# Tridiagonalisation: the panel-correction coefficients for wide trailing matrices, moved from per-tile matmuls to Vector tile sums and one matmul

A Trainium2 kernel in raw Bass, reviewed for correctness before it was run.

## The reference

~~~python
import numpy as np
import jax
import jax.numpy as jnp
def _softmax(x, axis=-1):
    return jax.nn.softmax(x, axis=axis)
def _gelu(x):
    return jax.nn.gelu(x, approximate=True)
def _silu(x):
    return jax.nn.silu(x)
def _sigmoid(x):
    return jax.nn.sigmoid(x)
def _layernorm(x, axis=-1, eps=1e-05):
    m = jnp.mean(x, axis=axis, keepdims=True)
    v = jnp.var(x, axis=axis, keepdims=True)
    return (x - m) / jnp.sqrt(v + eps)
def _scatter_add(tgt, idx, src, axis=0):
    return tgt.at[idx].add(src)
def _segment_sum(src, seg, n):
    return jax.ops.segment_sum(src, seg, n)
kernel_name = 'mk_adj_preln_d4_adj_r2_a49517'
def setup_inputs(seed: int=0):
    np.random.seed(seed)
    _w = jnp.asarray
    def _rec_inputs():
        import jax
        import jax.numpy as jnp
        _gk = jax.random.key(seed)
        x = -0.0003929 + 0.9999 * jax.random.normal(jax.random.fold_in(_gk, 1), (8, 1024, 128), jnp.float32)
        _w = (1.0 + jnp.arange(1024, dtype=jnp.float32)) ** (-0.5)
        _w = _w / _w.mean()
        _pij = jnp.clip(0.0078125 * _w[:, None] * _w[None, :], 0.0, 1.0)
        _a = jax.random.uniform(jax.random.fold_in(_gk, 2), (1024, 1024)) < _pij
        _a = jnp.logical_or(_a, jnp.swapaxes(_a, -1, -2))
        _a = jnp.logical_or(_a, jnp.eye(1024, dtype=bool))
        _af = _a.astype(jnp.float32)
        _af = _af * jax.random.uniform(jax.random.fold_in(_gk, 3), (1024, 1024), jnp.float32, 0.05, 1)
        adj = _af
        return (x, adj)
    x, adj = _rec_inputs()
    def _L0_gnn_setup():
        import jax, jax.numpy as jnp
        import numpy as np
        EPS = 1e-05
        def _batchnorm(x, gamma, beta):
            mu = jnp.mean(x, axis=0)
            var = jnp.var(x, axis=0)
            return (x - mu) * jax.lax.rsqrt(var + EPS) * gamma + beta
        key = jax.random.key(seed)
        ks = jax.random.split(key, 4)
        b, n, d, h, o = (32, 1024, 128, 256, 128)
        features = jax.random.normal(ks[0], (b, n, d), dtype=jnp.float32)
        A = jax.random.uniform(ks[1], (n, n), dtype=jnp.float32)
        lim1 = float(np.sqrt(6.0 / (d + h)))
        W1 = jax.random.uniform(ks[2], (h, d), minval=-lim1, maxval=lim1, dtype=jnp.float32)
        b1 = jnp.zeros((h,), jnp.float32)
        lim2 = float(np.sqrt(6.0 / (h + o)))
        W2 = jax.random.uniform(ks[3], (o, h), minval=-lim2, maxval=lim2, dtype=jnp.float32)
        b2 = jnp.zeros((o,), jnp.float32)
        g1 = jnp.ones((h,), jnp.float32)
        be1 = jnp.zeros((h,), jnp.float32)
        g2 = jnp.ones((o,), jnp.float32)
        be2 = jnp.zeros((o,), jnp.float32)
        return {'features': features, 'A': A, 'W1': W1, 'b1': b1, 'g1': g1, 'be1': be1, 'W2': W2, 'b2': b2, 'g2': g2, 'be2': be2}
    _L0_gnn_all = _L0_gnn_setup()
    _L0_gnn_in = {k: v for k, v in _L0_gnn_all.items() if k in ('W1', 'b1', 'g1', 'be1', 'W2', 'b2', 'g2', 'be2')}
    del _L0_gnn_all
    def _L1_gnn_setup():
        import jax, jax.numpy as jnp
        import numpy as np
        B, N, C, D = (8, 1024, 128, 128)
        NEG = -1e+16
        key = jax.random.key(seed)
        k1, k2, k3, k4, k5 = jax.random.split(key, 5)
        inputs = jax.random.normal(k1, (B, N, C), dtype=jnp.float32)
        graph = jax.random.bernoulli(k2, 0.5, (N, N)).astype(jnp.float32)
        W = jax.random.normal(k3, (C, D), dtype=jnp.float32) * (1.0 / np.sqrt(C))
        b_lin = jax.random.normal(k4, (D,), dtype=jnp.float32) * 0.02
        b = jax.random.normal(k5, (D,), dtype=jnp.float32)
        return {'inputs': inputs, 'graph': graph, 'W': W, 'b_lin': b_lin, 'b': b}
    _L1_gnn_all = _L1_gnn_setup()
    _L1_gnn_in = {k: v for k, v in _L1_gnn_all.items() if k in ('W', 'b_lin', 'b')}
    del _L1_gnn_all
    def _L2_gnn_setup():
        import jax, jax.numpy as jnp
        import numpy as np
        B, N, D_IN, HID, D_OUT = (64, 512, 128, 128, 128)
        key = jax.random.key(seed)
        kf, ka, kw1, kw2 = jax.random.split(key, 4)
        features = jax.random.normal(kf, (B, N, D_IN), dtype=jnp.float32)
        A = jax.random.uniform(ka, (N, N), dtype=jnp.float32)
        A = 0.5 * (A + A.T)
        lim1 = float(np.sqrt(6.0 / (D_IN + HID)))
        lim2 = float(np.sqrt(6.0 / (HID + D_OUT)))
        W1 = jax.random.uniform(kw1, (D_IN, HID), minval=-lim1, maxval=lim1, dtype=jnp.float32)
        b1 = jnp.zeros((HID,), jnp.float32)
        W2 = jax.random.uniform(kw2, (HID, D_OUT), minval=-lim2, maxval=lim2, dtype=jnp.float32)
        b2 = jnp.zeros((D_OUT,), jnp.float32)
        return {'features': features, 'A': A, 'W1': W1, 'b1': b1, 'W2': W2, 'b2': b2}
    _L2_gnn_all = _L2_gnn_setup()
    _L2_gnn_in = {k: v for k, v in _L2_gnn_all.items() if k in ('W1', 'b1', 'W2', 'b2')}
    del _L2_gnn_all
    def _L3_gnn_setup():
        import jax, jax.numpy as jnp
        import numpy as np
        ALPHA = 0.2
        key = jax.random.key(seed)
        k1, k2, k3, k4 = jax.random.split(key, 4)
        B, N, Fin, Fout = (8, 1024, 128, 128)
        h = jax.random.normal(k1, (B, N, Fin), dtype=jnp.float32)
        adj = jax.random.randint(k2, (N, N), 0, 2).astype(jnp.float32)
        adj = jnp.maximum(adj, jnp.eye(N, dtype=jnp.float32))
        def xavier(k, shape, gain=1.414):
            fan_in, fan_out = (shape[0], shape[1])
            a = gain * np.sqrt(6.0 / (fan_in + fan_out))
            return jax.random.uniform(k, shape, dtype=jnp.float32, minval=-a, maxval=a)
        W = xavier(k3, (Fin, Fout))
        a = xavier(k4, (2 * Fout, 1))
        return {'h': h, 'adj_matrix': adj, 'W': W, 'a': a}
    _L3_gnn_all = _L3_gnn_setup()
    _L3_gnn_in = {k: v for k, v in _L3_gnn_all.items() if k in ('W', 'a')}
    del _L3_gnn_all
    return {'x': x, 'adj': adj, 'L0_gnn_W1': _L0_gnn_in['W1'], 'L0_gnn_b1': _L0_gnn_in['b1'], 'L0_gnn_g1': _L0_gnn_in['g1'], 'L0_gnn_be1': _L0_gnn_in['be1'], 'L0_gnn_W2': _L0_gnn_in['W2'], 'L0_gnn_b2': _L0_gnn_in['b2'], 'L0_gnn_g2': _L0_gnn_in['g2'], 'L0_gnn_be2': _L0_gnn_in['be2'], 'L1_gnn_W': _L1_gnn_in['W'], 'L1_gnn_b_lin': _L1_gnn_in['b_lin'], 'L1_gnn_b': _L1_gnn_in['b'], 'L2_gnn_W1': _L2_gnn_in['W1'], 'L2_gnn_b1': _L2_gnn_in['b1'], 'L2_gnn_W2': _L2_gnn_in['W2'], 'L2_gnn_b2': _L2_gnn_in['b2'], 'L3_gnn_W': _L3_gnn_in['W'], 'L3_gnn_a': _L3_gnn_in['a']}
def reference(x, adj, L0_gnn_W1, L0_gnn_b1, L0_gnn_g1, L0_gnn_be1, L0_gnn_W2, L0_gnn_b2, L0_gnn_g2, L0_gnn_be2, L1_gnn_W, L1_gnn_b_lin, L1_gnn_b, L2_gnn_W1, L2_gnn_b1, L2_gnn_W2, L2_gnn_b2, L3_gnn_W, L3_gnn_a):
    import jax
    import jax.numpy as jnp
    def _L0_gnn_ref(features, A, W1, b1, g1, be1, W2, b2, g2, be2):
        import jax, jax.numpy as jnp
        import numpy as np
        EPS = 1e-05
        def _batchnorm(x, gamma, beta):
            mu = jnp.mean(x, axis=0)
            var = jnp.var(x, axis=0)
            return (x - mu) * jax.lax.rsqrt(var + EPS) * gamma + beta
        b, n, d = features.shape
        A_norm = A + jnp.eye(n, dtype=A.dtype)
        deg = jnp.sum(A_norm, axis=0) + jnp.sum(A_norm, axis=1) - jnp.diagonal(A_norm)
        dinv = jax.lax.rsqrt(deg)
        A_hat = A_norm * dinv[:, None] * dinv[None, :]
        agg = jnp.einsum('nm,bmd->bnd', A_hat, features)
        x = agg.reshape(-1, d)
        h = jax.nn.relu(_batchnorm(x @ W1.T + b1, g1, be1))
        out = h @ W2.T + b2
        out = _batchnorm(out, g2, be2)
        return out.reshape(b, n, -1)
    def _L1_gnn_ref(inputs, graph, W, b_lin, b):
        import jax, jax.numpy as jnp
        import numpy as np
        B, N, C, D = (8, 1024, 128, 128)
        NEG = -1e+16
        h = jnp.einsum('bnc,cd->bnd', inputs, W) + b_lin
        scores = jnp.einsum('bnd,bmd->bnm', h, h) * graph[None, :, :]
        scores = jnp.where(scores == 0.0, NEG, scores)
        attention = jax.nn.softmax(scores, axis=2)
        return jnp.einsum('bnm,bmd->bnd', attention, h) + b
    def _L2_gnn_ref(features, A, W1, b1, W2, b2):
        import jax, jax.numpy as jnp
        import numpy as np
        B, N, D_IN, HID, D_OUT = (64, 512, 128, 128, 128)
        deg = jnp.sum(A, axis=0) + jnp.sum(A, axis=1) - jnp.diagonal(A)
        d_inv_sqrt = jnp.where(deg > 0, jax.lax.rsqrt(deg), 0.0)
        L = jnp.diag(deg) - A
        L_norm = d_inv_sqrt[:, None] * L * d_inv_sqrt[None, :]
        _, U = jnp.linalg.eigh(L_norm)
        agg = jnp.einsum('mn,bnd->bmd', U.T, features)
        h = jax.nn.relu(agg @ W1 + b1)
        out = h @ W2 + b2
        return jnp.einsum('nm,bmd->bnd', U, out)
    def _L3_gnn_ref(h, adj_matrix, W, a):
        import jax, jax.numpy as jnp
        import numpy as np
        ALPHA = 0.2
        Fout = W.shape[1]
        Wh = jnp.einsum('bnf,fo->bno', h, W)
        a1, a2 = (a[:Fout, 0], a[Fout:, 0])
        s1 = Wh @ a1
        s2 = Wh @ a2
        e = s1[:, :, None] + s2[:, None, :]
        e = jnp.where(e >= 0, e, ALPHA * e)
        e = jnp.where(adj_matrix[None] == 0, -jnp.inf, e)
        attention = jax.nn.softmax(e, axis=-1)
        h_prime = jnp.einsum('bij,bjo->bio', attention, Wh)
        return h_prime
    h = jnp.maximum(_layernorm(x, axis=-1), 0.0)
    x = x + _L0_gnn_ref(h, adj, L0_gnn_W1, L0_gnn_b1, L0_gnn_g1, L0_gnn_be1, L0_gnn_W2, L0_gnn_b2, L0_gnn_g2, L0_gnn_be2)
    h = jnp.maximum(_layernorm(x, axis=-1), 0.0)
    x = x + _L1_gnn_ref(h, adj, L1_gnn_W, L1_gnn_b_lin, L1_gnn_b)
    h = jnp.maximum(_layernorm(x, axis=-1), 0.0)
    x = x + _L2_gnn_ref(h, adj, L2_gnn_W1, L2_gnn_b1, L2_gnn_W2, L2_gnn_b2)
    h = jnp.maximum(_layernorm(x, axis=-1), 0.0)
    x = x + _L3_gnn_ref(h, adj, L3_gnn_W, L3_gnn_a)
    return x
_drawn_inputs = setup_inputs
def setup_inputs(seed=0):
    import zlib
    import numpy as np
    out = dict(_drawn_inputs(seed))
    spreads = {'L0_gnn_b1': (0.0, 0.8),
     'L0_gnn_g1': (1.0, 0.2),
     'L0_gnn_be1': (0.0, 0.1),
     'L0_gnn_b2': (0.0, 0.8),
     'L0_gnn_g2': (1.0, 0.2),
     'L0_gnn_be2': (0.0, 0.1),
     'L2_gnn_b1': (0.0, 0.1),
     'L2_gnn_b2': (0.0, 0.1)}
    factors = {'L1_gnn_b_lin': 4.829}
    for name, (base, spread) in spreads.items():
        noise = np.random.default_rng([zlib.crc32(name.encode()), seed]).standard_normal(out[name].shape)
        drawn = base * np.exp(spread * noise) if base else spread * noise
        out[name] = jnp.asarray(drawn.astype(out[name].dtype))
    for name, factor in factors.items():
        out[name] = (out[name] * factor).astype(out[name].dtype)
    return out
~~~

## The kernel before

This version passed the check below.

Parts that the change does not touch are left out, as marked.

~~~python
from contextlib import ExitStack, contextmanager
import concourse.bass as bass
from concourse import mybir
ALU = mybir.AluOpType
ACT = mybir.ActivationFunctionType
F32 = mybir.dt.float32
BF16 = mybir.dt.bfloat16
AX_X = mybir.AxisListType.X
P = 128
N = 1024
NT = N // P
RETIRED = []
@contextmanager
def semaphore(nc, name):
    handle = nc.alloc_semaphore(name=name)
    yield handle
    RETIRED.append(handle)
def recycle_semaphores(nc):
    nc.clear_and_free_semaphores(list(RETIRED))
    RETIRED.clear()
    nc.all_engine_barrier()
def load_adjacency(nc, S, adj, tag="0"):
    with semaphore(nc, "adj_loaded" + tag) as adj_loaded, nc.Block() as block:
# ... lines 24 to 29 left out
def build_constants(nc, S):
    with semaphore(nc, "filled") as filled, semaphore(nc, "selected") as selected, nc.Block() as block:
        @block.gpsimd
        def _(pool):
            nc.gpsimd.memset(S["ident"][:, :], 0.0).then_inc(filled, 1)
            nc.gpsimd.memset(S["ones"][:, :], 1.0).then_inc(filled, 1)
            pool.wait_ge(filled, 2)
            nc.gpsimd.affine_select(out=S["ident"][:, :], in_=S["ident"][:, :], compare_op=ALU.not_equal, fill=1.0,
# ... lines 38 to 41 left out
def clear_reflectors(nc, S):
    with semaphore(nc, "v_cleared") as v_cleared, nc.Block() as block:
# ... lines 44 to 47 left out
def build_laplacian(nc, S, gcn=False):
    A, L, ident = S["adj"], S["L"], S["ident"]
    with ExitStack() as ctx:
        tag = "g" if gcn else "l"
        sem = lambda n: ctx.enter_context(semaphore(nc, tag + n))
        turned = [ctx.enter_context(nc.psum_tensor(f"{tag}lap_turned{k}", [P, 2, 512], F32)) for k in range(2)]
        drow = ctx.enter_context(nc.psum_tensor(tag + "lap_drow", [P, 2, 512], F32))
        st = ctx.enter_context(nc.sbuf_tensor(tag + "lap_stat", [P, 12, NT], F32))
        junk = ctx.enter_context(nc.sbuf_tensor(tag + "lap_junk", [P, N], F32))
        dg = ctx.enter_context(nc.sbuf_tensor(tag + "lap_diag", [P, NT, P], F32))
# ... lines 58 to 128 left out
NB_P = 32
PADC = 5 * NB_P + 16
XC = N + 5 * NB_P + 1
FILL = {6: 8, 5: 10, 4: 10, 3: 10}
def tridiagonalise(nc, S):
    A, V, ident, ones = S["L"], S["V"], S["ident"], S["ones"]
    dB, eB, hinv = S["dB"], S["eB"], S["hinv"]
    with ExitStack() as ctx:
        sem = lambda n: ctx.enter_context(semaphore(nc, "tri_" + n))
        sb = lambda n, s, d=F32: ctx.enter_context(nc.sbuf_tensor("tri_" + n, s, d))
        ps = lambda n, s: ctx.enter_context(nc.psum_tensor("tri_" + n, s, F32))
        xm = sb("xm", [P, NT]); vm = sb("vm", [P, NT]); x2 = sb("x2", [P, NT]); x3 = sb("x3", [P, NT])
        gx = sb("gx", [P, NT]); fB = sb("fB", [P, NT]); nB = sb("nB", [P, NT]); Bc = sb("Bc", [P, NT]); sM = sb("sM", [P, NT])
        Cf = sb("Cf", [P, NT]); vmc = sb("vmc", [P, NT]); zh = sb("zh", [P, NT]); q1 = sb("q1", [P, NT])
        rowsum = sb("rowsum", [P, NT]); corr = sb("corr", [P, NT]); t1 = sb("t1", [P, NT]); qa = sb("qa", [P, NT]); q = sb("q", [P, NT])
        zS = sb("zS", [P, NB_P, NT]); BnS = sb("BnS", [P, NB_P, NT]); part = sb("part", [P, 1]); kp = sb("kp", [P, 1]); mu = sb("mu", [P, 1]); tiny = sb("tiny", [P, 1])
        sg = sb("sg", [P, 1]); rt = sb("rt", [P, 1]); S2 = sb("S2", [P, 1]); one_half = sb("one_half", [P, 2]); fl = sb("fl", [P, NB_P]); s4 = sb("s4", [P, NB_P, 2])
        pair = sb("pair", [P, NB_P, 2]); inv = sb("inv", [P, 2])
        prodb = sb("prodb", [P, NT * 2 * NB_P]); prodc = sb("prodc", [P, NT * 2 * NB_P]); tr = sb("tr", [P, NT * 32])
        Cw = sb("Cw", [P, NT, NB_P]); Hw = sb("Hw", [P, NB_P, NT]); Mw = sb("Mw", [P, NB_P, NT]); hot2 = sb("hot2", [P, NB_P]); half_M = sb("half_M", [P, NB_P, NT])
        eS = sb("eS", [P, NB_P]); tauS = sb("tauS", [P, NB_P]); dS = sb("dS", [P, NB_P]); dq = sb("dq", [P, NB_P]); kS = sb("kS", [P, NB_P]); DS = sb("DS", [P, N])
        low = sb("low", [P, P]); half = sb("half", [P, P])
        PTa, PTb = (S["Y"][:, k, :] for k in range(2))
        ybank = ps("y", [P, 512]); rbank = ps("r", [P, 512]); kbank = ps("k", [P, 512]); pbank = ps("p", [P, 512])
        ring = [ps(f"ring{k}", [P, 512]) for k in range(4)]
        y = ybank[:, 0:NT * 32]; rows = lambda s: rbank[:, 0:2 * s]; coefs = lambda s: ring[0][:, 0:2 * s]; sigma = ring[1][:, 0:1]; c_sum = ring[2][:, 0:1]
        pivot = lambda s: pbank[:, 2 * s:2 * s + 2]
        kappa = lambda s: kbank[:, s:s + 1]
        sigma_v = kbank[:, NB_P:NB_P + 1]
        names = ("x_ready", "norm_part", "norm_ready", "pivot_ready", "root_ready", "rows_ready", "coefs_ready", "mv_ready", "xm_ready", "inv_ready", "s4_ready",
                 "sM_ready", "vm_ready", "v_ready", "w_ready", "kappa_part", "kappa_ready", "z_ready", "c_ready", "Bn_ready", "pool_step", "chain",
                 "fl_ready", "Cf_ready", "sum_ready", "gx_ready", "t_ready", "vmc_ready", "zh_ready", "norm_again")
        handles = tuple(sem(n) for n in names)
        (x_ready, norm_part, norm_ready, pivot_ready, root_ready, rows_ready, coefs_ready, mv_ready, xm_ready, inv_ready, s4_ready,
         sM_ready, vm_ready, v_ready, w_ready, kappa_part, kappa_ready, z_ready, c_ready, Bn_ready, pool_step, chain,
         fl_ready, Cf_ready, sum_ready, gx_ready, t_ready, vmc_ready, zh_ready, norm_again) = handles
        numbers = sorted(h.num for h in handles)
        starts = [i for i, v in enumerate(numbers) if i == 0 or numbers[i - 1] != v - 1]
        step_ranges = [range(numbers[i], numbers[j - 1] + 1) for i, j in zip(starts, starts[1:] + [len(numbers)])]
        panel_done, saved, window_ready, turned, turned_copied, prod_ready, updated, start_ready, low_ready, last_ready, tables_ready, first_part, first_norm, first_root, last_norm = map(
            sem, ("panel_done", "saved", "window_ready", "turned", "turned_copied", "prod_ready", "updated", "start_ready", "low_ready", "last_ready", "tables_ready", "first_part", "first_norm", "first_root", "last_norm"))
        block = ctx.enter_context(nc.Block())
        LP = P // NB_P
        bodies = [(b, p, 1, 1 if b == p == 0 else 0, NB_P - 1 if (b, p) == (NT - 1, LP - 1) else NB_P) for b in range(NT) for p in range(LP)]
        last_body = len(bodies) - 1
        few = lambda T: T <= 2
        norm_first = lambda T: T <= 3
        idle = lambda T: FILL.get(T, 0)
        def chunks(b):
            T = NT - b
            return [(m, c0, min(512, T * P - c0)) for m in range(T) for c0 in range(0, T * P, 512)]
        per_chunks = [len(chunks(bd[0])) if k != last_body else 0 for k, bd in enumerate(bodies)]
        count = [bd[2] for bd in bodies]
        chunks_before = [sum(per_chunks[i] * count[i] for i in range(k)) for k in range(len(bodies))]
# ... lines 183 to 189 left out
        def _(pool):
# ... lines 191 to 199 left out
            for k, (b, it0, cnt, s0, s1) in enumerate(bodies):
                T = NT - b
                for it in range(cnt):
                    pool.wait_ge(window_ready, it + (panels_before[k] + 1))
                    for s in range(s0, s1):
# ... lines 205 to 209 left out
                        if few(T):
                            pool.wait_ge(fl_ready, r + 1)
                            nc.gpsimd.tensor_scalar(fB[:, b:NT], half_M[:, s, 0:T], fl[:, s:s + 1], None, ALU.mult).then_inc(pool_step, 1)
                            pool.wait_ge(pool_step, 3 * r + 1)
                            nc.gpsimd.tensor_tensor(nB[:, b:NT], fB[:, b:NT], half_M[:, s, 0:T], ALU.subtract).then_inc(pool_step, 1)
                            if s:
                                pool.wait_ge(sum_ready, r + 1 if s0 else r)
                                nc.gpsimd.tensor_tensor(col, Cw[:, b:NT, s], rowsum[:, b:NT], ALU.add).then_inc(Bn_ready, 1)
                                pool.wait_ge(Bn_ready, r + 1 if s0 else r)
# ... lines 219 to 228 left out
                        nc.gpsimd.tensor_tensor(A[:, b:NT, N + s:N + s + 4 * NB_P + 1:2 * NB_P], vm[:, b:NT].unsqueeze(2).broadcast_to([P, T, 3]),
                                                Hw[:, s, 0:T].unsqueeze(2).broadcast_to([P, T, 3]), ALU.add).then_inc(v_ready, 1)
        @block.tensor
        def _(pe):
            def four(out, lhsT, rhs, start=True, stop=True):
                for g in range(4):
                    last = nc.tensor.matmul(out[32 * g:32 * g + 32, :], lhsT, rhs, start=start, stop=stop)
                return last
            def first_step(k):
# ... lines 238 to 240 left out
                four(pivot(s), Hw[:, s, 0:1].broadcast_to([P, 32]), A[:, b, XC - 1:XC + 1])
                four(sigma_v, ones[:, 0:32], part[:, :]).then_inc(first_norm, 1)
            def rows_updated(k, t):
                if k == 0:
# ... lines 245 to 248 left out
            for k, (b, it0, cnt, s0, s1) in enumerate(bodies):
                T = NT - b
                for it in range(cnt):
# ... lines 252 to 254 left out
                    for s in range(s0, s1):
# ... lines 256 to 266 left out
                        if r:
                            pe.wait_ge(x_ready, r)
                            four(pivot(s), hot, A[:, b, XC - 1:XC + 1]).then_inc(pivot_ready, 1)
                        first = T if T <= 2 else 1
                        if not few(T):
                            for t in range(first):
                                product(t)
                        if r:
                            pe.wait_ge(norm_part, r)
                            four(sigma, ones[:, 0:32], part[:, :]).then_inc(norm_ready, 1)
                        if few(T):
                            if r:
                                four(sigma_v, ones[:, 0:32], part[:, :]).then_inc(norm_again, 1)
                            for t in range(first):
                                product(t)
                        if s:
                            if r:
                                pe.wait_ge(w_ready, r)
                            four(rows(s), hot, w_v(b, s)).then_inc(rows_ready, 1)
                            for t in range(T):
                                last = four(coefs(s), A[:, b + t, XC:XC + 1].broadcast_to([P, 32]), w_v(b + t, s), start=(t == 0), stop=(t == T - 1))
                            last.then_inc(coefs_ready, 1)
                        for t in range(first, T):
                            product(t)
                        for _ in range(idle(T)):
                            nc.tensor.matmul(ring[3][:, 0:P], S["ident16"][:, :], S["ident16"][:, :], start=True, stop=True)
                        if few(T):
                            pe.wait_ge(t_ready, r + 1)
                            pe.wait_ge(gx_ready, r + 1)
                            tm = t1 if s else tr[:, 0:NT * 32].rearrange("p (t m) -> p t m", m=32)[:, :, 0]
                            t0 = b if s else 0
                            for t in range(T):
                                last = four(kappa(s), gx[:, b + t:b + t + 1].broadcast_to([P, 32]), tm[:, t0 + t:t0 + t + 1], start=(t == 0), stop=(t == T - 1))
                            last.then_inc(kappa_ready, 1)
                            pe.wait_ge(zh_ready, r + 1)
                            for t in range(T):
                                four(c_sum, gx[:, b + t:b + t + 1].broadcast_to([P, 32]), zh[:, b + t:b + t + 1], start=(t == 0), stop=False)
                        else:
                            pe.wait_ge(kappa_part, r + 1)
                            four(kappa(s), half[:, 0:32], kp[:, :]).then_inc(kappa_ready, 1)
                            four(c_sum, half[:, 0:32], kp[:, :], stop=False)
                        pe.wait_ge(z_ready, r + 1)
                        four(c_sum, hot2[:, s:s + 1].broadcast_to([P, 32]), zS[:, s, 0:1], start=False).then_inc(c_ready, 1)
                    if k == last_body:
                        continue
                    pe.wait_ge(w_ready, s1 - s0)
                    for f in range(2):
                        for t in range(T):
# ... lines 315 to 326 left out
            S_ = bodies[last_body][4] - bodies[last_body][3]
            pe.wait_ge(w_ready, S_)
            pe.wait_ge(x_ready, S_)
            four(rows(NB_P - 1), Hw[:, NB_P - 1, 0:1].broadcast_to([P, 32]), w_v(NT - 1, NB_P - 1)).then_inc(rows_ready, 1)
            pe.wait_ge(last_ready, 4)
            four(sigma, ones[:, 0:32], part[:, :]).then_inc(last_norm, 1)
            for c in range(2):
                last = nc.tensor.matmul(ring[2 + c][:, :], ones[:, :], DS[:, c * 512:(c + 1) * 512], start=True, stop=True)
            last.then_inc(last_norm, 1)
        @block.scalar
        def _(act):
# ... lines 338 to 348 left out
            for k, (b, it0, cnt, s0, s1) in enumerate(bodies):
                T = NT - b
                for it in range(cnt):
# ... lines 352 to 357 left out
                    act.wait_ge(updated, it * per_chunks[k] + (chunks_before[k] + 1))
                    nc.scalar.activation(Cw[:, b:NT, :], A[:, b:NT, bass.ds(i0, NB_P)], ACT.Copy).then_inc(window_ready, 1)
                    for s in range(s0, s1):
                        r = s - s0
# ... lines 362 to 367 left out
                        else:
                            if r == 0:
                                act.wait_ge(window_ready, pn + 1)
                            act.wait_ge(fl_ready, r + 1)
                            nc.scalar.activation(Cf[:, b:NT], Cw[:, b:NT, s], ACT.Copy, scale=fl[:, s:s + 1]).then_inc(Cf_ready, 1)
                        act.wait_ge(inv_ready, r + 1)
                        act.wait_ge(xm_ready, r + 1)
                        nc.scalar.activation(vm[:, b:NT], xm[:, b:NT], ACT.Copy, scale=inv[:, 1:2]).then_inc(vm_ready, 1)
                        if few(T):
                            act.wait_ge(s4_ready, r + 1)
                            act.wait_ge(vm_ready, r + 1)
                            nc.scalar.activation(vmc[:, b:NT], vm[:, b:NT], ACT.Copy, scale=s4[:, s, 1:2]).then_inc(vmc_ready, 1)
                            tm = t1[:, b:NT] if s else tr[:, 0:T * 32].rearrange("p (t m) -> p t m", m=32)[:, :, 0]
                            act.wait_ge(t_ready, r + 1)
                            nc.scalar.activation(zh[:, b:NT], tm, ACT.Copy, scale=s4[:, s, 1:2]).then_inc(zh_ready, 1)
                    W = s1 - s0
                    j0 = i0 + (s0 - 1)
                    if k != last_body:
                        act.wait_ge(w_ready, W)
                        tables(k + 1)
                        act.wait_ge(turned, pn * 2 + 1)
# ... lines 389 to 399 left out
        def _(dve):
            V_ = nc.vector
# ... lines 402 to 412 left out
            dve.wait_ge(saved, 1)
            V_.tensor_tensor(A[:, 0, XC:XC + 1], A[:, 0, XC:XC + 1], low[:, 0:1], ALU.mult).then_inc(updated, 1)
            links = 0
            def mark(ins):
# ... lines 417 to 422 left out
            def norm(b, ready):
                X = xcol(b)
                V_.tensor_tensor_reduce(out=x2[:, b:NT], in0=X, in1=X, scale=1.0, scalar=0.0, op0=ALU.mult, op1=ALU.add,
                                        accum_out=part[:, 0:1]).then_inc(ready, 1)
            def first_pair(k):
# ... lines 428 to 435 left out
                if few(NT - b):
                    ins.then_inc(fl_ready, 1)
                elif s:
                    mark(ins)
# ... lines 440 to 449 left out
            for k, (b, it0, cnt, s0, s1) in enumerate(bodies):
                T = NT - b
                act_t = slice(b, NT)
                for it in range(cnt):
# ... lines 454 to 456 left out
                    for s in range(s0, s1):
                        r = s - s0
                        X = xcol(b); H_ = Hw[:, s, 0:T]; z = zS[:, s, 0:T]
# ... lines 460 to 464 left out
                        if few(T):
                            pre = r + 1 if s0 else r
                            if r:
                                dve.wait_ge(pivot_ready, r)
                                k_sg = mark(V_.tensor_scalar(sg[:, :], pivot(s)[:, 1:2], 0.0, -0.5, ALU.is_ge, ALU.add))
                                dve.wait_ge(norm_again, r)
                                V_.tensor_scalar(f1, pivot(s)[:, 1:2], pivot(s)[:, 1:2], sigma_v, ALU.mult, ALU.is_lt).then_inc(fl_ready, 1)
                                dve.wait_ge(root_ready, r)
                                kk = mark(V_.reciprocal(rt[:, :], mu[:, :]))
# ... lines 474 to 478 left out
                                if s:
                                    dve.wait_ge(coefs_ready, pre)
                                    k_c = mark(V_.tensor_tensor(c3(prodc), v_w(b)[:, :, :, 0:s], spread(coefs(s)), ALU.mult))
                                after(kk)
                                after(k_sg)
                                kk = mark(V_.scalar_tensor_tensor(out=pair[:, s, :], in0=S2[:, :].broadcast_to([P, 2]), scalar=sg[:, :], in1=pivot(s), op0=ALU.mult, op1=ALU.add))
                                if s:
                                    after(k_b)
                                    V_.tensor_reduce(rowsum[:, act_t], c3(prodb), mybir.AxisListType.XY, ALU.add).then_inc(sum_ready, 1)
                                    after(k_c)
                                    k_c = mark(V_.tensor_reduce(corr[:, act_t], c3(prodc), mybir.AxisListType.XY, ALU.add))
# ... lines 490 to 495 left out
                            else:
                                ins.then_inc(t_ready, 1)
                            dve.wait_ge(inv_ready, r + 1)
                            V_.scalar_tensor_tensor(out=gx[:, act_t], in0=X, scalar=inv[:, 0:1], in1=H_, op0=ALU.mult, op1=ALU.add).then_inc(gx_ready, 1)
                            if s:
                                after(k_t)
                                after(k_c)
                                V_.tensor_tensor(tm, trc, corr[:, act_t], ALU.add).then_inc(t_ready, 1)
                            dve.wait_ge(fl_ready, r + 1)
                            V_.scalar_tensor_tensor(out=s4[:, s, :], in0=one_half[:, :], scalar=inv[:, 0:1], in1=f1.broadcast_to([P, 2]), op0=ALU.mult, op1=ALU.mult).then_inc(s4_ready, 1)
                            dve.wait_ge(t_ready, r + 1)
                            kk = mark(V_.tensor_tensor(qa[:, act_t], tm, Mw[:, s, 0:T], ALU.mult))
                            dve.wait_ge(Cf_ready, r + 1)
                            if s:
                                dve.wait_ge(sum_ready, pre)
                                k_f = mark(V_.scalar_tensor_tensor(out=q1[:, act_t], in0=rowsum[:, act_t], scalar=f1, in1=Cf[:, act_t], op0=ALU.mult, op1=ALU.add))
                                colf = q1[:, act_t]
# ... lines 513 to 521 left out
                            dve.wait_ge(kappa_ready, r + 1)
                            dve.wait_ge(vmc_ready, r + 1)
                            after(kk)
                            V_.scalar_tensor_tensor(out=X, in0=vmc[:, act_t], scalar=kappa(s), in1=q[:, act_t], op0=ALU.mult, op1=ALU.subtract).then_inc(x_ready, 1)
                            if s + 1 < s1:
                                dve.wait_ge(x_ready, r + 1)
# ... lines 528 to 530 left out
                            V_.scalar_tensor_tensor(out=wcol(b, s), in0=vcol(b, s).unsqueeze(2).broadcast_to([P, T, 2]), scalar=c_sum, in1=z.unsqueeze(2).broadcast_to([P, T, 2]),
                                                    op0=ALU.mult, op1=ALU.subtract).then_inc(w_ready, 1)
                        else:
                            if r:
                                if not norm_first(T):
                                    dve.wait_ge(x_ready, r)
                                    norm(b, norm_part)
                                dve.wait_ge(pivot_ready, r)
                                k_sg = mark(V_.tensor_scalar(sg[:, :], pivot(s)[:, 1:2], 0.0, -0.5, ALU.is_ge, ALU.add))
                                dve.wait_ge(root_ready, r)
                                kk = mark(V_.reciprocal(rt[:, :], mu[:, :]))
                            if s:
                                dve.wait_ge(rows_ready, r + 1 if s0 else r)
                                k_b = mark(V_.tensor_tensor(c3(prodb), v_w(b)[:, :, :, 0:s], spread(rows(s)), ALU.mult))
# ... lines 545 to 548 left out
                            if s:
                                after(k_b)
                                k_b = mark(V_.tensor_reduce(rowsum[:, act_t], c3(prodb), mybir.AxisListType.XY, ALU.add))
                            if r:
                                after(kk)
                                kk = mark(V_.scalar_tensor_tensor(out=pair[:, s, :], in0=S2[:, :].broadcast_to([P, 2]), scalar=sg[:, :], in1=pivot(s), op0=ALU.mult, op1=ALU.add))
                            if s:
                                dve.wait_ge(coefs_ready, r + 1 if s0 else r)
                                k_c = mark(V_.tensor_tensor(c3(prodc), v_w(b)[:, :, :, 0:s], spread(coefs(s)), ALU.mult))
                            if r:
                                after(kk)
                                V_.reciprocal(inv[:, :], pair[:, s, :]).then_inc(inv_ready, 1)
                            if s:
                                after(k_b)
                                V_.tensor_tensor(BnS[:, s, 0:T], Cw[:, act_t, s], rowsum[:, act_t], ALU.add).then_inc(Bn_ready, 1)
                                after(k_c)
                                k_c = mark(V_.tensor_reduce(corr[:, act_t], c3(prodc), mybir.AxisListType.XY, ALU.add))
                            dve.wait_ge(inv_ready, r + 1)
                            if not s:
                                dve.wait_ge(Bn_ready, r + 1)
                            V_.tensor_scalar(c4, inv[:, 0:1], f1, None, ALU.mult).then_inc(s4_ready, 1)
                            k_t = mark(V_.scalar_tensor_tensor(out=gx[:, act_t], in0=X, scalar=inv[:, 0:1], in1=H_, op0=ALU.mult, op1=ALU.add))
                            dve.wait_ge(mv_ready, r + 1)
                            k_t = mark(V_.transpose(tr[:, 0:T * 32], y[:, 0:T * 32]))
                            after(k_t)
                            if s:
                                k_t = mark(V_.tensor_tensor(tm, trc, corr[:, act_t], ALU.add))
                                after(k_t)
                            dve.wait_ge(s4_ready, r + 1)
# ... lines 578 to 581 left out
                            dve.wait_ge(pool_step, 3 * r + 3)
                            V_.scalar_tensor_tensor(out=z, in0=tm, scalar=c4, in1=fB[:, act_t], op0=ALU.mult, op1=ALU.add).then_inc(z_ready, 1)
                            after(kk)
                            kk = mark(V_.tensor_tensor(q[:, act_t], qa[:, act_t], Bc[:, act_t], ALU.add))
                            dve.wait_ge(kappa_ready, r + 1)
                            dve.wait_ge(vm_ready, r + 1)
                            after(kk)
                            V_.scalar_tensor_tensor(out=X, in0=vm[:, act_t], scalar=kappa(s), in1=q[:, act_t], op0=ALU.mult, op1=ALU.subtract).then_inc(x_ready, 1)
                            if norm_first(T) and s + 1 < s1:
                                dve.wait_ge(x_ready, r + 1)
# ... lines 592 to 594 left out
                            V_.scalar_tensor_tensor(out=wcol(b, s), in0=vcol(b, s).unsqueeze(2).broadcast_to([P, T, 2]), scalar=c_sum, in1=z.unsqueeze(2).broadcast_to([P, T, 2]),
                                                    op0=ALU.mult, op1=ALU.subtract).then_inc(w_ready, 1)
                    if k != last_body:
                        dve.wait_ge(x_ready, s1 - s0)
# ... lines 599 to 634 left out
            L_ = NB_P - 1
            c3 = prodb[:, 0:2 * L_].rearrange("p (f s) -> p f s", f=2)
            dve.wait_ge(rows_ready, L_)
            dve.wait_ge(x_ready, L_)
            dve.wait_ge(w_ready, L_)
            dve.wait_ge(saved, 4 * sum(count) + 1)
            V_.tensor_tensor(c3, v_w(b)[:, 0, :, 0:L_], rows(L_).rearrange("p (f s) -> p f s", f=2), ALU.mult).then_inc(last_ready, 1)
            dve.wait_ge(last_ready, 1)
            V_.tensor_reduce(rowsum[:, b:NT], c3, mybir.AxisListType.XY, ALU.add).then_inc(last_ready, 1)
            dve.wait_ge(last_ready, 2)
            V_.tensor_tensor(DS[:, N - 1:N], Cw[:, b, NB_P - 1:NB_P], rowsum[:, b:NT], ALU.add).then_inc(last_ready, 1)
            V_.scalar_tensor_tensor(out=part[:, 0:1], in0=A[:, b, XC:XC + 1], scalar=2.0, in1=ident[:, P - 1:P], op0=ALU.mult, op1=ALU.mult)
            dve.wait_ge(last_ready, 3)
# ... lines 648 to 654 left out
EPS = 1e-5
NB = 8
D = 128
GR = NB * NT
def flat(ap):
    return ap.rearrange("p a c -> p (a c)")
def norm_relu(nc, S, tag):
    x, h = S["x"], S["h"]
    with ExitStack() as ctx:
        sem = lambda n: ctx.enter_context(semaphore(nc, f"ln{tag}_" + n))
        sb = lambda n, s: ctx.enter_context(nc.sbuf_tensor(f"ln{tag}_" + n, s, F32))
# ... lines 666 to 681 left out
        def _(dve):
            V = nc.vector
# ... lines 684 to 690 left out
            def square_sum(b):
                dve.wait_ge(squared, b + 1)
                V.reduce_sum(ss[:, b * NT:(b + 1) * NT], sq[:, b % 2, :, :], axis=AX_X).then_inc(summed, 1)
            for b in range(NB):
                g = slice(b * NT, (b + 1) * NT)
# ... lines 696 to 711 left out
def load_rows(nc, S, x):
    with semaphore(nc, "x_loaded") as x_loaded, nc.Block() as block:
# ... lines 714 to 718 left out
def store_rows(nc, S, out):
    with semaphore(nc, "out_stored") as out_stored, nc.Block() as block:
# ... lines 721 to 725 left out
def gcn_layer(nc, S, prm):
    x, h, aT = S["x"], S["h"], S["aT"]
    F2, CH, NC = 2, 512, 2 * NB
    with ExitStack() as ctx:
        sem = lambda n: ctx.enter_context(semaphore(nc, "gcn_" + n))
        sb = lambda n, s: ctx.enter_context(nc.sbuf_tensor("gcn_" + n, s, F32))
# ... lines 732 to 736 left out
        psA = [ctx.enter_context(nc.psum_tensor(f"gcn_psA{k}", [P, CH], F32)) for k in range(2)]
        psZ = [ctx.enter_context(nc.psum_tensor(f"gcn_psZ{k}", [P, CH], F32)) for k in range(4)]
        psT = [ctx.enter_context(nc.psum_tensor(f"gcn_psT{k}", [P, 4, P], F32)) for k in range(2)]
# ... lines 740 to 760 left out
        def _(pe):
            pe.wait_ge(loaded, 176)
            for f in range(F2):
                nc.tensor.transpose(psT[0][:, f, :], w1[:, f, :], S["ident"][:, :]).then_inc(w_turned, 1)
                nc.tensor.transpose(psT[0][:, 2 + f, :], w2[:, f * P:(f + 1) * P], S["ident"][:, :]).then_inc(w_turned, 1)
            pe.wait_ge(w_ready, 2)
            with pe.Fori(0, NB) as b:
                pe.wait_ge(hb_ready, b + 1)
# ... lines 769 to 827 left out
        def _(dve):
            V = nc.vector
# ... lines 830 to 847 left out
            dve.wait_ge(w_turned, 4)
            V.tensor_copy(w1T[:, :, :], psT[0][:, 0:2, :]).then_inc(w_ready, 1)
            V.tensor_copy(w2T[:, :, :], psT[0][:, 2:4, :]).then_inc(w_ready, 1)
            with dve.Fori(0, NB) as b:
                for c in range(2):
# ... lines 853 to 870 left out
def attention_layer(nc, S, prm, dot):
    x, h, adj, ident = S["x"], S["h"], S["adj"], S["ident"]
    tag = "dot_" if dot else "gat_"
    T = NT
    ALL = NB * T
    with ExitStack() as ctx:
        sem = lambda n: ctx.enter_context(semaphore(nc, tag + n))
        sb = lambda n, s: ctx.enter_context(nc.sbuf_tensor(tag + n, s, F32))
        ps = lambda n, s: ctx.enter_context(nc.psum_tensor(tag + n, s, F32))
# ... lines 880 to 891 left out
        PE_PARTS = {0: "turn h", 2: "g", 3: "gT", 5: "sums"}
        ACT_PARTS = {1: "hT", 4: "gT", 5: "s2"}
        DVE_PARTS = {2: "g", 5: "s1"}
# ... lines 895 to 1019 left out
        def _(dve):
            V = nc.vector
            dve.wait_ge(loaded, 64)
            if dot:
                V.tensor_tensor(x[:, :, :], x[:, :, :], rows[:, 1, :].unsqueeze(1).broadcast_to([P, GR, D]), ALU.add).then_inc(chain, 1)
            else:
                V.tensor_scalar(rep[:, :], S["ones"][:, :], cols[:, 1:2], None, ALU.mult).then_inc(rep_ready, 1)
                V.tensor_scalar(adj[:, :, :], adj[:, :, :], 0.0, -1e30, ALU.is_equal, ALU.mult).then_inc(chain, 1)
            dve.wait_ge(chain, 1)
# ... lines 1029 to 1033 left out
            def part(b, what):
                if what == "g":
                    dve.wait_ge(g_done, b + 1)
                    if dot:
                        V.tensor_tensor(g[:, b % 2, :, :], psW[:, :, :].rearrange("p a (c d) -> p (a c) d", d=D),
                                        rows[:, 0, :].unsqueeze(1).broadcast_to([P, NT, D]), ALU.add).then_inc(g_copied, 1)
                    else:
                        V.tensor_copy(g[:, b % 2, :, :], psW[:, :, :].rearrange("p a (c d) -> p (a c) d", d=D)).then_inc(g_copied, 1)
# ... lines 1042 to 1085 left out
def spectral_layer(nc, S, prm):
    x, h, U, UT = S["x"], S["h"], S["U"], S["UT"]
    with ExitStack() as ctx:
        sem = lambda n: ctx.enter_context(semaphore(nc, "spec_" + n))
        sb = lambda n, s: ctx.enter_context(nc.sbuf_tensor("spec_" + n, s, F32))
        ps = lambda n, s: ctx.enter_context(nc.psum_tensor("spec_" + n, s, F32))
# ... lines 1092 to 1149 left out
        def _(dve):
            V = nc.vector
            dve.wait_ge(loaded, 64)
            with dve.Fori(0, NB) as b:
                for c in range(2):
                    dve.wait_ge(o_done, b * 2 + (c + 1))
                    V.tensor_tensor(h[:, bass.ds(b * NT + 4 * c, 4), :], psO[c][:, :, :], b2[:, :].unsqueeze(1).broadcast_to([P, 4, D]), ALU.add).then_inc(o_copied, 1)
            k = 0
            xv = x[:, :, :].rearrange("p (b t) d -> p b t d", t=NT)
# ... lines 1159 to 1165 left out
def turn_matrix(nc, S, src, dst, tag):
    with ExitStack() as ctx:
        pst = [ctx.enter_context(nc.psum_tensor(f"{tag}_ps{k}", [P, 2, 512], F32)) for k in range(4)]
        done = ctx.enter_context(semaphore(nc, tag + "_done"))
        copied = [ctx.enter_context(semaphore(nc, tag + f"_copied{k}")) for k in range(2)]
# ... lines 1171 to 1189 left out
def back_transform(nc, S):
    V_, U = S["V"], S["U"]
    with ExitStack() as ctx:
        sem = lambda n: ctx.enter_context(semaphore(nc, "bt_" + n))
        sb = lambda n, s: ctx.enter_context(nc.sbuf_tensor("bt_" + n, s, F32))
# ... lines 1195 to 1197 left out
        psG = [ctx.enter_context(nc.psum_tensor(f"bt_psG{k}", [P, 2, 512], F32)) for k in range(4)]
# ... lines 1199 to 1202 left out
        ROUNDS = 6
# ... lines 1204 to 1265 left out
        def _(dve):
            V = nc.vector
# ... lines 1268 to 1303 left out
REFINE = 3
PTS = 7
GRP = 8
PACK = 8
KEEP = 1e-20
I32 = mybir.dt.int32
def eigenvalues(nc, S):
    dB, eB, nep, ne2p, lam, ident = S["dB"], S["eB"], S["nep"], S["ne2p"], S["lam"], S["ident"]
    HP = P // 2
    M = N // 2
    B = 2 * NT
    W = B * PTS
    HW = W // 2
    NG = M // GRP
    GRID = HP * W
    ROWS = 4
    FILLS = HP // ROWS
    NPASS = REFINE + 1
    with ExitStack() as ctx:
        sem = lambda n: ctx.enter_context(semaphore(nc, "ev_" + n))
        sb = lambda n, s, d=F32: ctx.enter_context(nc.sbuf_tensor("ev_" + n, s, d))
# ... lines 1325 to 1334 left out
        other = ctx.enter_context(nc.psum_tensor("ev_other", [P, 512], F32))[:, 0:2 * W].rearrange("p (s w) -> p s w", s=2)
        agree = ctx.enter_context(nc.psum_tensor("ev_agree", [P, 512], F32))[:, 0:GRP // 2 * W]
        turned = ctx.enter_context(nc.psum_tensor("ev_turned", [P, 512], F32))[:, 0:NT]
        pairs = [ctx.enter_context(nc.psum_tensor(f"ev_pairs{k}", [P, 512], F32)) for k in range(2)]
        spread = [ctx.enter_context(nc.psum_tensor(f"ev_spread{k}", [P, 512], F32))[:, 0:ROWS * W] for k in range(2)] + [bank[:, 0:ROWS * W] for bank in pairs]
# ... lines 1340 to 1427 left out
        def _(dve):
# ... lines 1429 to 1433 left out
            V = nc.vector
# ... lines 1435 to 1561 left out
SEG = 16
SCALE = 4.0
NSEG = N // SEG
def eigenvectors(nc, S):
    dB, nep, ne2p, lam, lim, Y = S["dB"], S["nep"], S["ne2p"], S["lam"], S["lim"], S["Y"]
    J = NSEG
    TJ = NT * J
    with ExitStack() as ctx:
        sem = lambda n: ctx.enter_context(semaphore(nc, "vec_" + n))
        sb = lambda n, s, d=F32: ctx.enter_context(nc.sbuf_tensor("vec_" + n, s, d))
# ... lines 1572 to 1574 left out
        D_, E_, R_ = stj(Dm[:, :]), stj(Em[:, :]), stj(flat(Y[:, :, :]))
        rot = Em[:, 0:6 * TJ].rearrange("p (k f t j) -> p k f t j", f=2, t=NT, j=J)
        gA, gB0, gB1 = (Em[:, (6 + 2 * k) * TJ:(8 + 2 * k) * TJ].rearrange("p (f t j) -> p f t j", t=NT, j=J) for k in range(3))
        MF, MB = (Dm[:, 4 * k * TJ:4 * (k + 1) * TJ].rearrange("p (o i t j) -> p o i t j", i=2, t=NT, j=J) for k in range(2))
# ... lines 1579 to 1581 left out
        VF = sb("VF", [P, 2, NT, J]); VB = sb("VB", [P, 2, NT, J]); muF = sb("muF", [P, NT, J]); muB = sb("muB", [P, NT, J])
# ... lines 1583 to 1618 left out
        def _(dve):
# ... lines 1620 to 1628 left out
            V = nc.vector
# ... lines 1630 to 1668 left out
            POW = (0x7F800000, 0x7F000000, ALU.bitwise_and, ALU.bitwise_xor)
# ... lines 1670 to 1878 left out
def program(nc, x, adj, prm, out):
    RETIRED.clear()
    with ExitStack() as ctx:
        sb = lambda n, s, d=F32: ctx.enter_context(nc.sbuf_tensor(n, s, d))
        mat = lambda n, k=N: nc.sbuf_tensor(n, [P, NT, k], F32)
        S = {"ident": sb("ident", [P, P]), "ident16": sb("ident16", [P, P], BF16), "ones": sb("ones", [P, P]), "deg": sb("deg", [P, NT]),
# ... lines 1885 to 1887 left out
        with mat("adj0") as a:
            S["adj"] = a
            load_adjacency(nc, S, adj)
            with mat("aT") as aT:
# ... lines 1892 to 1894 left out
                with nc.sbuf_tensor("h0", [P, GR, D], F32) as h:
# ... lines 1896 to 1898 left out
            with nc.sbuf_tensor("h1", [P, GR, D], F32) as h:
# ... lines 1900 to 1903 left out
        with ExitStack() as keep:
            kb = lambda n, s: keep.enter_context(nc.sbuf_tensor(n, s, F32))
            S["Y"] = UT = kb("UT", [P, NT, N])
            with ExitStack() as eig:
                eb = lambda n, s: eig.enter_context(nc.sbuf_tensor(n, s, F32))
# ... lines 1909 to 1920 left out
                with nc.sbuf_tensor("Dm", [P, NT * N], F32) as Dm, nc.sbuf_tensor("Em", [P, NT * N], F32) as Em:
# ... lines 1922 to 1930 left out
            with mat("U1") as U1:
                turn_matrix(nc, S, UT, U1, "uu")
                S["U"], S["UT"] = U1, UT
                with nc.sbuf_tensor("h2", [P, GR, D], F32) as h:
# ... lines 1935 to 1937 left out
        with mat("adj2") as a, nc.sbuf_tensor("h3", [P, GR, D], F32) as h:
# ... lines 1939 to 1943 left out
_INS = ['x', 'adj', 'L0_gnn_W1', 'L0_gnn_b1', 'L0_gnn_g1', 'L0_gnn_be1', 'L0_gnn_W2', 'L0_gnn_b2', 'L0_gnn_g2', 'L0_gnn_be2', 'L1_gnn_W', 'L1_gnn_b_lin', 'L1_gnn_b', 'L2_gnn_W1', 'L2_gnn_b1', 'L2_gnn_W2', 'L2_gnn_b2', 'L3_gnn_W', 'L3_gnn_a']
def kernel(**inputs):
# ... lines 1946 to 1951 left out
    for name in _INS:
        a = _np.ascontiguousarray(inputs[name])
        arrays[f"in_{name}_dram"] = a
        args[name] = nc.dram_tensor(f"in_{name}_dram", a.shape, _mybir.dt.from_np(a.dtype), kind="ExternalInput").ap()
    out = nc.dram_tensor("out_0_dram", (8, 1024, 128), F32, kind="ExternalOutput").ap()
# ... lines 1957 to 1960 left out
~~~

## The change

For trailing matrices of seven or eight row tiles, the products of the current column with the panel's stored reflector and update columns no longer take T groups of four small matmuls on the Tensor engine. The Vector engine multiplies the stored columns by the column, sums over the row tiles into `tsum`, and one group of four matmuls against `ones` finishes the sum over partitions. That group is issued before the last three matrix-vector products, and the correction is applied after `gx`, so the new Vector work overlaps the matrix-vector product. Narrower matrices keep the old path.

~~~diff
--- before.py
+++ after.py
@@ -143,9 +143,9 @@
         rowsum = sb("rowsum", [P, NT]); corr = sb("corr", [P, NT]); t1 = sb("t1", [P, NT]); qa = sb("qa", [P, NT]); q = sb("q", [P, NT])
         zS = sb("zS", [P, NB_P, NT]); BnS = sb("BnS", [P, NB_P, NT]); part = sb("part", [P, 1]); kp = sb("kp", [P, 1]); mu = sb("mu", [P, 1]); tiny = sb("tiny", [P, 1])
         sg = sb("sg", [P, 1]); rt = sb("rt", [P, 1]); S2 = sb("S2", [P, 1]); one_half = sb("one_half", [P, 2]); fl = sb("fl", [P, NB_P]); s4 = sb("s4", [P, NB_P, 2])
         pair = sb("pair", [P, NB_P, 2]); inv = sb("inv", [P, 2])
-        prodb = sb("prodb", [P, NT * 2 * NB_P]); prodc = sb("prodc", [P, NT * 2 * NB_P]); tr = sb("tr", [P, NT * 32])
+        prodb = sb("prodb", [P, NT * 2 * NB_P]); prodc = sb("prodc", [P, NT * 2 * NB_P]); tsum = sb("tsum", [P, 2 * NB_P]); tr = sb("tr", [P, NT * 32])
         Cw = sb("Cw", [P, NT, NB_P]); Hw = sb("Hw", [P, NB_P, NT]); Mw = sb("Mw", [P, NB_P, NT]); hot2 = sb("hot2", [P, NB_P]); half_M = sb("half_M", [P, NB_P, NT])
         eS = sb("eS", [P, NB_P]); tauS = sb("tauS", [P, NB_P]); dS = sb("dS", [P, NB_P]); dq = sb("dq", [P, NB_P]); kS = sb("kS", [P, NB_P]); DS = sb("DS", [P, N])
         low = sb("low", [P, P]); half = sb("half", [P, P])
         PTa, PTb = (S["Y"][:, k, :] for k in range(2))
@@ -156,13 +156,13 @@
         kappa = lambda s: kbank[:, s:s + 1]
         sigma_v = kbank[:, NB_P:NB_P + 1]
         names = ("x_ready", "norm_part", "norm_ready", "pivot_ready", "root_ready", "rows_ready", "coefs_ready", "mv_ready", "xm_ready", "inv_ready", "s4_ready",
                  "sM_ready", "vm_ready", "v_ready", "w_ready", "kappa_part", "kappa_ready", "z_ready", "c_ready", "Bn_ready", "pool_step", "chain",
-                 "fl_ready", "Cf_ready", "sum_ready", "gx_ready", "t_ready", "vmc_ready", "zh_ready", "norm_again")
+                 "fl_ready", "Cf_ready", "sum_ready", "gx_ready", "t_ready", "vmc_ready", "zh_ready", "norm_again", "tile_sums")
         handles = tuple(sem(n) for n in names)
         (x_ready, norm_part, norm_ready, pivot_ready, root_ready, rows_ready, coefs_ready, mv_ready, xm_ready, inv_ready, s4_ready,
          sM_ready, vm_ready, v_ready, w_ready, kappa_part, kappa_ready, z_ready, c_ready, Bn_ready, pool_step, chain,
-         fl_ready, Cf_ready, sum_ready, gx_ready, t_ready, vmc_ready, zh_ready, norm_again) = handles
+         fl_ready, Cf_ready, sum_ready, gx_ready, t_ready, vmc_ready, zh_ready, norm_again, tile_sums) = handles
         numbers = sorted(h.num for h in handles)
         starts = [i for i, v in enumerate(numbers) if i == 0 or numbers[i - 1] != v - 1]
         step_ranges = [range(numbers[i], numbers[j - 1] + 1) for i, j in zip(starts, starts[1:] + [len(numbers)])]
         panel_done, saved, window_ready, turned, turned_copied, prod_ready, updated, start_ready, low_ready, last_ready, tables_ready, first_part, first_norm, first_root, last_norm = map(
@@ -172,8 +172,9 @@
         bodies = [(b, p, 1, 1 if b == p == 0 else 0, NB_P - 1 if (b, p) == (NT - 1, LP - 1) else NB_P) for b in range(NT) for p in range(LP)]
         last_body = len(bodies) - 1
         few = lambda T: T <= 2
         norm_first = lambda T: T <= 3
+        wide = lambda T: T >= 7
         idle = lambda T: FILL.get(T, 0)
         def chunks(b):
             T = NT - b
             return [(m, c0, min(512, T * P - c0)) for m in range(T) for c0 in range(0, T * P, 512)]
@@ -282,12 +283,16 @@
                         if s:
                             if r:
                                 pe.wait_ge(w_ready, r)
                             four(rows(s), hot, w_v(b, s)).then_inc(rows_ready, 1)
-                            for t in range(T):
-                                last = four(coefs(s), A[:, b + t, XC:XC + 1].broadcast_to([P, 32]), w_v(b + t, s), start=(t == 0), stop=(t == T - 1))
-                            last.then_inc(coefs_ready, 1)
+                            if not wide(T):
+                                for t in range(T):
+                                    last = four(coefs(s), A[:, b + t, XC:XC + 1].broadcast_to([P, 32]), w_v(b + t, s), start=(t == 0), stop=(t == T - 1))
+                                last.then_inc(coefs_ready, 1)
                         for t in range(first, T):
+                            if s and wide(T) and t == T - 3:
+                                pe.wait_ge(tile_sums, r + 1 if s0 else r)
+                                four(coefs(s), ones[:, 0:32], tsum[:, 0:2 * s]).then_inc(coefs_ready, 1)
                             product(t)
                         for _ in range(idle(T)):
                             nc.tensor.matmul(ring[3][:, 0:P], S["ident16"][:, :], S["ident16"][:, :], start=True, stop=True)
                         if few(T):
@@ -534,8 +539,18 @@
                             if r:
                                 if not norm_first(T):
                                     dve.wait_ge(x_ready, r)
                                     norm(b, norm_part)
+                            if s and wide(T):
+                                f_s_t = prodc[:, 0:T * 2 * s].rearrange("p (f s t) -> p f s t", f=2, t=T)
+                                if r:
+                                    dve.wait_ge(w_ready, r)
+                                V_.tensor_tensor(f_s_t, v_w(b)[:, :, :, 0:s].rearrange("p t f s -> p f s t"),
+                                                 X.unsqueeze(1).unsqueeze(1).broadcast_to([P, 2, s, T]), ALU.mult).then_inc(chain, 1)
+                                links += 1
+                                after(links)
+                                V_.tensor_reduce(tsum[:, 0:2 * s], prodc[:, 0:T * 2 * s].rearrange("p (c t) -> p c t", t=T), AX_X, ALU.add).then_inc(tile_sums, 1)
+                            if r:
                                 dve.wait_ge(pivot_ready, r)
                                 k_sg = mark(V_.tensor_scalar(sg[:, :], pivot(s)[:, 1:2], 0.0, -0.5, ALU.is_ge, ALU.add))
                                 dve.wait_ge(root_ready, r)
                                 kk = mark(V_.reciprocal(rt[:, :], mu[:, :]))
@@ -551,24 +566,30 @@
                                 k_b = mark(V_.tensor_reduce(rowsum[:, act_t], c3(prodb), mybir.AxisListType.XY, ALU.add))
                             if r:
                                 after(kk)
                                 kk = mark(V_.scalar_tensor_tensor(out=pair[:, s, :], in0=S2[:, :].broadcast_to([P, 2]), scalar=sg[:, :], in1=pivot(s), op0=ALU.mult, op1=ALU.add))
-                            if s:
+                            if s and not wide(T):
                                 dve.wait_ge(coefs_ready, r + 1 if s0 else r)
                                 k_c = mark(V_.tensor_tensor(c3(prodc), v_w(b)[:, :, :, 0:s], spread(coefs(s)), ALU.mult))
                             if r:
                                 after(kk)
                                 V_.reciprocal(inv[:, :], pair[:, s, :]).then_inc(inv_ready, 1)
                             if s:
                                 after(k_b)
                                 V_.tensor_tensor(BnS[:, s, 0:T], Cw[:, act_t, s], rowsum[:, act_t], ALU.add).then_inc(Bn_ready, 1)
+                            if s and not wide(T):
                                 after(k_c)
                                 k_c = mark(V_.tensor_reduce(corr[:, act_t], c3(prodc), mybir.AxisListType.XY, ALU.add))
                             dve.wait_ge(inv_ready, r + 1)
                             if not s:
                                 dve.wait_ge(Bn_ready, r + 1)
                             V_.tensor_scalar(c4, inv[:, 0:1], f1, None, ALU.mult).then_inc(s4_ready, 1)
                             k_t = mark(V_.scalar_tensor_tensor(out=gx[:, act_t], in0=X, scalar=inv[:, 0:1], in1=H_, op0=ALU.mult, op1=ALU.add))
+                            if s and wide(T):
+                                dve.wait_ge(coefs_ready, r + 1 if s0 else r)
+                                k_c = mark(V_.tensor_tensor(c3(prodc), v_w(b)[:, :, :, 0:s], spread(coefs(s)), ALU.mult))
+                                after(k_c)
+                                mark(V_.tensor_reduce(corr[:, act_t], c3(prodc), mybir.AxisListType.XY, ALU.add))
                             dve.wait_ge(mv_ready, r + 1)
                             k_t = mark(V_.transpose(tr[:, 0:T * 32], y[:, 0:T * 32]))
                             after(k_t)
                             if s:
~~~

## The check

The check is the build for the chip, then a run in the instruction-level simulator with its race detector on. The run must end, and the outputs must be finite and agree with the reference within bounds. The ways it can end:

A. it passes
B. a data race: two accesses to the same memory (SBUF, PSUM or DRAM) that nothing orders, a PSUM bank conflict among them
C. a semaphore race: a wait that different increments can meet, or an increment or clear that is not ordered with a wait and can change what the wait sees
D. deadlock or hang: instructions wait on each other for ever, whether the build finds the cycle, the simulator stops, or the run times out
E. NaN or inf turns up in an output or on the way
F. wrong values: finite, but they differ from the reference by more than the check allows
G. a read of memory that was never written or still holds another tile's data, or an access out of bounds
H. the build refuses the kernel: no space, an operand or instruction that the hardware rules do not allow, or a check of the builder such as low-precision accumulation
I. the chip stops the program with an error

## The review, before the run

**Semaphore counts.** `tile_sums` gets one increment per step with `s` nonzero and `T >= 7`. The Tensor engine waits for `r + 1 if s0 else r`. In body 0 (`s0 = 1`), s=1 is r=0 and waits for 1. In later bodies, s=1 is r=1 and waits for 1. Both match, and `coefs_ready` follows the same rule. The new semaphore is in `handles`, so `step_ranges` includes it.

**Deadlock.** The Tensor engine issues pivot, `product(0)`, sigma, rows and products up to T-4 before it waits on `tile_sums`. Vector produces `tile_sums` after `norm` and needs only its own `w_ready` and `x_ready`. Vector waits on `coefs_ready` only after `gx`. There is no cycle.

**Reuse of buffers.**
- `tsum`: the next write follows this step's `coefs_ready` wait, which follows the matmul that reads it.
- `prodc`: the tile-sum reduce reads it, then `tile_sums`, then `coefs_ready`, then the second write. The `corr` reduce is covered by `after(k_t)` on the later transpose.
- `ring[0]`: the next coefs write waits for `tile_sums`, which Vector raises after it has read the previous value.
- Size: T·2·s is at most 8·62 = 496, against 512 columns. `tsum` needs 62 of 64.

**Same-engine ordering.** The Trainium skill's VectorE page says the drain does not make a read-after-write safe. The multiply is followed by `after(links)`, and `w_ready` covers the newest w column. The exception is body 0, r=0, s=1: column 0 is now read before `rows_ready`. Its initial clearing is not shown, so a small race risk remains.

**Build rules.** The multiply has three free dimensions per operand, and the broadcast of `X` is plain. The extra SBUF is 256 bytes per partition.

**Order of the coefficients: the least trusted place.** The old matmul used `w_v(b + t, s)` as its moving operand, so `coefs` held (w·x, v·x). The consumer is `v_w(b)[:, :, :, 0:s]` times `spread(coefs(s))`, which gives V(Wᵀx) + W(Vᵀx), the symmetric rank-2 correction.

The new multiply takes `v_w(b)[:, :, :, 0:s].rearrange("p t f s -> p f s t")`. The reduce keeps (f s) order, and the ones matmul keeps it again. `coefs` now holds (v·x, w·x), while the consumer is unchanged. The result is V(Vᵀx) + W(Wᵀx).

The two views cannot share an order. The pool writes v at offsets s, s+64 and s+128, leaving the blocks between for w, so the layout alternates V W V W V. The final step multiplies `v_w(b)[:, 0, :, 0:L_]` by `rows(L_)` with no flip, and `rows` comes from `w_v`. That is right only if `w_v` is `v_w` with its halves exchanged. `spread` serves both `rows` and `coefs`, so it cannot hide the exchange on one path.

**What the numbers do.** The error starts at s=2 of the first panel and affects all eight panels with T of 8 or 7. Reflectors appear to be scaled with about 1 at the pivot, so |v|² lies between 1 and 2. True |w| is estimated at a few tenths.

The false term is positive semidefinite. It adds earlier v directions to w, and the next column contains that w in full because v is 1 at the pivot. Successive reflectors therefore align.

With aligned tails, the size a of w follows roughly a' = ½(k + Σa²), where k counts earlier reflectors. That gives about 0.5, 1.1, 2.2, 5, 19, 190, 1.8e4, 1.7e8, 1e16. The next coefs and `corr` products pass the fp32 range well inside a 31-step panel. Inf in sigma then meets a zero reciprocal and becomes NaN in `pair`, `inv`, V and the tridiagonal. `back_transform` carries it into U, and the spectral layer adds it to x.

If growth were milder, the reflectors would stay finite and orthogonal, but U would be the wrong basis and the values would be wrong. That is the main rival.

A 1%, B 6%, C 1%, D 1%, E 61%, F 27%, G 1%, H 2%, I 0%.

Forecast: E

## The result

The version produced NaN or inf.

~~~text
NonfiniteError: tri_part has 124 nonfinite elements, 96.875%
~~~

## The repair

A later version passed the same check. Against the failing version:

~~~diff
--- before.py
+++ after.py
@@ -538,19 +538,19 @@
                         else:
                             if r:
                                 if not norm_first(T):
                                     dve.wait_ge(x_ready, r)
                                     norm(b, norm_part)
                             if s and wide(T):
                                 f_s_t = prodc[:, 0:T * 2 * s].rearrange("p (f s t) -> p f s t", f=2, t=T)
                                 if r:
                                     dve.wait_ge(w_ready, r)
-                                V_.tensor_tensor(f_s_t, v_w(b)[:, :, :, 0:s].rearrange("p t f s -> p f s t"),
+                                V_.tensor_tensor(f_s_t, A[:, b:NT, N + NB_P:N + 3 * NB_P].rearrange("p t (f s) -> p f s t", f=2)[:, :, 0:s, :],
                                                  X.unsqueeze(1).unsqueeze(1).broadcast_to([P, 2, s, T]), ALU.mult).then_inc(chain, 1)
                                 links += 1
                                 after(links)
                                 V_.tensor_reduce(tsum[:, 0:2 * s], prodc[:, 0:T * 2 * s].rearrange("p (c t) -> p c t", t=T), AX_X, ALU.add).then_inc(tile_sums, 1)
                             if r:
                                 dve.wait_ge(pivot_ready, r)
                                 k_sg = mark(V_.tensor_scalar(sg[:, :], pivot(s)[:, 1:2], 0.0, -0.5, ALU.is_ge, ALU.add))
                                 dve.wait_ge(root_ready, r)
                                 kk = mark(V_.reciprocal(rt[:, :], mu[:, :]))
~~~

## Why

**The fault.** It is the operand order in the new multiply: `V_.tensor_tensor(f_s_t, v_w(b)[:, :, :, 0:s].rearrange("p t f s -> p f s t"),`. Its consumer is unchanged: `V_.tensor_tensor(c3(prodc), v_w(b)[:, :, :, 0:s], spread(coefs(s)), ALU.mult)`, followed by a reduce over f and s into `corr`.

The consumer multiplies the V block by the first half of `coefs` and the W block by the second half. The symmetric correction V(Wᵀx) + W(Vᵀx) therefore needs `coefs` = (w·x, v·x). The removed matmuls gave that order, because their moving operand was `w_v(b + t, s)`.

The new multiply, the reduce to `tsum` and the matmul against `ones` all keep the order of their input. From `v_w` they deliver (v·x, w·x), so `corr` becomes V(Vᵀx) + W(Wᵀx).

**How it reaches the message.**
- `V_.tensor_tensor(tm, trc, corr[:, act_t], ALU.add)` adds the wrong term to the matrix-vector product.
- `tm` enters `z`, and through it the stored w column. For wide T the lines that form `qa` are left out, so the way from `tm` to `q` is not all printed. `X` is then `vm` times kappa minus `q`.
- The wrong term contains squares of the stored columns. Each bad w can therefore make later ones much larger, while `rows` and `rowsum` feed that w back into the next column.
- At the next step of the panel `norm` runs before the tile sums. It squares `X` and sums over the tiles into `accum_out=part[:, 0:1]`. In fp32 a square overflows once |x| passes about 1.8e19.

The tool reports `tri_part has 124 nonfinite elements, 96.875%`. `part` is `[P, 1]`, and 124 of 128 is 96.875%. That agrees with an overflow of these per-partition sums.

The term is used only for `T >= 7`, which is the eight panels of b = 0 and b = 1. At s = 1 of the first body only stored column 0 enters. If that column is zero at the start (the lines that would clear it are left out), the exchange has no effect until s = 2.

**The repair.** One expression changes: `A[:, b:NT, N + NB_P:N + 3 * NB_P].rearrange("p t (f s) -> p f s t", f=2)[:, :, 0:s, :]`. The pool writes v through `A[:, b:NT, N + s:N + s + 4 * NB_P + 1:2 * NB_P]`, so v blocks start at N, N + 64 and N + 128.

The new slice covers N + 32 to N + 95. Its f = 0 is the block between two v blocks, which is W, and its f = 1 is V. `tsum` now holds the partial sums, and `coefs` the totals, in the order (w·x, v·x), as the old matmuls gave it, and the consumer is right again. This is a cure: it changes the value computed and leaves every check and wait as it was. The other lines of the hunk are context.

Waits, counts, buffers and matmul placement are the same in the passing version. They had no part in the failure.

**Not settled.** The message does not give the step or panel. It does not explain why four partitions stayed finite. The growth rate is an estimate, not a measurement.

## On a chip

Yes, it would do harm: the wrong coefficients are plain fp32 arithmetic fixed by the operand views, so a chip would compute the same wrong correction, and overflow or a wrong eigenvector basis would reach the output. This rests on the code; no chip run is shown.

## The review in hindsight

The forecast was right, and for the right cause. The deciding step was to follow the (f, s) order from `v_w` through the reduce and the ones matmul to the unchanged `spread(coefs(s))`, and to compare it with the old `w_v` operand. The definitions of both views are left out, but the pool's v offsets and the final `rows` product fixed their relation. Estimating the growth then put NaN or inf ahead of wrong values.

One detail is where the fp32 range is passed first. The review let the "next coefs and `corr` products pass the fp32 range" and placed the inf in sigma after that. On its own series this is consistent: with w and `X` near 1e16, w·x is about 1e32 and its product with w about 1e48, in the same step. The other way is that `norm(b, norm_part)`, which in each wide step with r > 0 comes before the tile sums, squares an `X` that is finite but beyond about 1.8e19. The tool named `tri_part`, which fits an overflow in `norm`.

The 6% for a race rested on the read of column 0 before `rows_ready` at r = 0. The repair keeps the wait under the same `if r:`, so the read at r = 0 still has no `w_ready` wait, and it passes with the race detector on.

## What to carry to other kernels

When a product moves from one engine to another, write down the order of the old operand's blocks and follow it to the consumer that stays. Two views of the same memory with exchanged halves have equal shapes, so the build accepts either one.

Where the result feeds a recurrence, estimate how the error grows before choosing between wrong values and overflow. Then look in program order for the squares and higher products of the growing values, because fp32 can overflow there while the values themselves are still finite.
